# A change to a kernel

A Trainium2 kernel in raw Bass. Each change is traced through the code before it is run; then its result is given, and at the end why.

## The inputs

From the reference program:

~~~python
kernel_name = 'mk_xattn_ffn_d2_seqx_r4_8f97bb'
~~~

The reference program's inputs, by name, type and shape:

~~~text
x: float32 [32, 128, 256]
ctx_1024: float32 [32, 128, 256]
itok_BxS2_0_31: int32 [32, 128]
mask_BxS2_ff1: float32 [32, 128]
L0_xattn_Wq: float32 [256, 256]
L0_xattn_bq: float32 [256]
L0_xattn_Wk: float32 [256, 256]
L0_xattn_bk: float32 [256]
L0_xattn_Wv: float32 [256, 256]
L0_xattn_bv: float32 [256]
L0_xattn_Wo: float32 [256, 256]
L0_xattn_bo: float32 [256]
L0_ffn_router_w: float32 [8, 256]
L0_ffn_w1: float32 [8, 1024, 256]
L0_ffn_w2: float32 [8, 256, 1024]
L0_ffn_expert_scale: float32 [8]
L1_xattn_Wq_c: float32 [256, 256]
L1_xattn_bq_c: float32 [256]
L1_xattn_Wk_s: float32 [256, 256]
L1_xattn_bk_s: float32 [256]
L1_xattn_Wv_s: float32 [256, 256]
L1_xattn_bv_s: float32 [256]
L1_xattn_Wq_s: float32 [256, 256]
L1_xattn_bq_s: float32 [256]
L1_xattn_Wk_c: float32 [256, 256]
L1_xattn_bk_c: float32 [256]
L1_xattn_Wv_c: float32 [256, 256]
L1_xattn_bv_c: float32 [256]
L1_xattn_Wg: float32 [256, 512]
L1_xattn_bg: float32 [256]
L1_ffn_Wg: float32 [256, 8]
L1_ffn_bg: float32 [8]
L1_ffn_W1: float32 [8, 256, 1024]
L1_ffn_W2: float32 [8, 256, 1024]
L1_ffn_W3: float32 [8, 1024, 256]
~~~

## The kernel

This version passes the check below. Parts that the changes do not touch are left out, as marked.

~~~python
from contextlib import ExitStack
import concourse.bass as bass
import concourse.mybir as mybir
ALU = mybir.AluOpType
ACT = mybir.ActivationFunctionType
AX = mybir.AxisListType
F32, F16, I32, U32 = mybir.dt.float32, mybir.dt.float16, mybir.dt.int32, mybir.dt.uint32
P = 128
NB = 32
D = 256
DC = D // P
HEADS, HD = 16, 16
GH = 4
NG = HEADS // GH
E = 8
F = 1024
FC = F // P
T = NB * P
# ... lines 19 to 23 left out
SPARE0 = E * REGION0
DUMP0 = SPARE0 + P
CAP = int(T / E * 1.25)
SPARE1 = E * CAP
CBLK = CAP // P
# ... lines 29 to 32 left out
def cols(ap, n):
    return ap.unsqueeze(2).to_broadcast([ap.shape[0], ap.shape[1], n])
def build(nc, a, out):
    with ExitStack() as ctx:
        SHARED, WEIGHTS, WORK = 14 * 1024, E * CH0 * 2 * F * 2, 67424
# ... lines 38 to 50 left out
        sb = region(0, SHARED)
        owned = []
        def sem(name):
            s = nc.alloc_semaphore(name=name)
            owned.append(s)
            return s
        psem = sem
# ... lines 58 to 66 stand in the diff
        tri16 = sb("tri16", [P, P], F16)
        ones16 = sb("ones16", [P, P], F16)
        iota8 = sb("iota8", [P, E])
        regions = sb("region", [P, 2, E])
# ... lines 71 to 78 left out
        psum = ctx.enter_context(nc.psum_tensor("psum", [P, 8, 512], F32))
# ... lines 80 to 84 left out
        rstd2 = sb("rstd2", [P, 2, 2])
        xn = sb("xn", [P, D])
        xnT = sb("xnT", [P, DC, P])
        xn2 = sb("xn2", [P, 2, D])
# ... lines 89 to 95 stand in the diff
        def tile(t, b):
            return t[b * P:(b + 1) * P, :] if isinstance(b, int) else t[bass.ds(b * P, P), :]
        def row(t, b):
            return (t[b:b + 1, :] if isinstance(b, int) else t[bass.ds(b, 1), :]).to_broadcast([P, t.shape[1]])
# ... lines 100 to 108 left out
        def due(v):
            return not isinstance(v, int) or v > 0
# ... lines 111 to 116 left out
        def load_sems(name):
            return [sem(f"{name}_p{i}") for i in range(2)]
        def loads(b, p, m=1):
            return 16 * m + (b - p) * 8 * m
# ... lines 121 to 127 stand in the diff
        x3_st, row_st = load_sems("x3_st"), sem("row_st")
        A_WORK = 61184
# ... lines 130 to 135 left out
        f_ld, turn_done, turn_out, col_done, col_out, fold_done, fold_out = sem("f_load"), *(psem(f"f_{n}") for n in (
# ... lines 137 to 185 left out
        def first_attention():
            work = region(SHARED + WEIGHTS, A_WORK)
            stage = work("stage", [P, 2, F])
            def sa(name, shape, dt=F32):
                return work(name, shape, dt)
# ... lines 191 to 197 left out
            RB = 2
# ... lines 199 to 226 left out
            RG = 4
# ... lines 228 to 232 left out
            gslot, gsidx = sa("gslot", [P, RG * 2]), sa("gsidx", [P, 4, RG * 2], U32)
# ... lines 234 to 242 left out
            x1_st, xs_st, stage_ld = load_sems("x1_st"), load_sems("xs_st"), load_sems("stage_ld")
# ... lines 244 to 260 left out
            cnt_done, cnt_read, slot_steps, slot_ready, slots_kept = (psem(n) for n in (
                "cnt_done", "cnt_read", "slot_steps", "slot_ready", "slots_kept"))
            d8_ready, e8_ready, prob_ready, sec_ready, w_steps, w_ready = (psem(n) for n in (
                "d8_ready", "e8_ready", "prob_ready", "sec_ready", "w_steps", "w_ready"))
            GROUPS = [(b, RG) for b in range(0, NB - 2 * RG, RG)] + [(b, 2) for b in range(NB - 2 * RG, NB - RG, 2)]
            SINGLE = len(GROUPS)
            WGROUPS = GROUPS + [(NB - RG, RG)]
            GROUPS = GROUPS + [(b, 1) for b in range(NB - RG, NB)]
            group_of = {}
# ... lines 270 to 274 left out
            def last_of(b):
                if not inside(b):
                    return None
                g, j, n = group_of[b]
                return g if j == n - 1 else None
# ... lines 280 to 283 left out
            def place(g):
                first, n = GROUPS[g]
# ... lines 286 to 289 left out
            def scattered(g, p):
                return sum(32 * GROUPS[i][1] for i in range(g + 1) if i % 4 == p)
            def nth(b):
                return 16 * (b // 2 + 1)
            def a_sync(sp):
# ... lines 295 to 325 left out
                def store_n(b):
                    if inside(b):
                        sp.wait_ge(xn2_ready, b + 1)
                        sp.dma_start(tile(xs[0], b), xn2[:, b % 2, :]).then_inc(xs_st[b % 2], 16)
# ... lines 330 to 339 left out
                load_ctx(1)
# ... lines 341 to 349 stand in the diff
                load_ctx(2)
# ... lines 351 to 353 left out
                for b in range(NB + 3):
# ... lines 355 to 365 left out
                    if b > 0:
# ... lines 367 to 373 stand in the diff
                sp.sem_inc(a_left, 1)
            def a_pool(pool):
                bound = pool.to_reg(SPARE0 - 1)
# ... lines 377 to 380 left out
                pool.affine_select(out=ident[:, :], in_=ident[:, :], compare_op=ALU.not_equal, fill=1.0, base=0,
                                   pattern=[[-1, P]], channel_multiplier=1)
                pool.affine_select(out=ident16[:, :], in_=ident16[:, :], compare_op=ALU.not_equal, fill=1.0, base=0,
                                   pattern=[[-1, P]], channel_multiplier=1).then_inc(ident_ready, 1)
                pool.affine_select(out=tri16[:, :], in_=tri16[:, :], compare_op=ALU.is_ge, fill=0.0, base=0,
                                   pattern=[[1, P]], channel_multiplier=-1)
# ... lines 387 to 393 stand in the diff
                pool.iota(prow[:, :], pattern=[[P, BLOCKS0]], base=0, channel_multiplier=0, allow_small_or_imprecise_dtypes=True)
                pool.iota(pcol[:, :], pattern=[[0, 1]], base=0, channel_multiplier=1, allow_small_or_imprecise_dtypes=True)
                pool.iota(regions[:, 0, :], pattern=[[REGION0, E]], base=-1, channel_multiplier=0, allow_small_or_imprecise_dtypes=True)
                pool.iota(regions[:, 1, :], pattern=[[CAP, E]], base=-1 - SPARE1, channel_multiplier=0, allow_small_or_imprecise_dtypes=True)
# ... lines 398 to 440 left out
                def scatter(b, k):
                    g, j, n = group_of[b]
                    if j == 0 and k == 0:
                        pool.wait_ge(slot_ready, g + 1)
                    at = 2 * j + k
                    pool.indirect_dma_start(ids[0], bass.IndirectOffsetOnAxis(ap=gsidx[:, g % 4, at:at + 1], axis=0),
                                            pairs[:, b, :], None, bounds_check=bound, oob_is_err=False).then_inc(scat[g % 4], 16)
# ... lines 448 to 455 left out
                turn = {}
# ... lines 457 to 463 left out
                pool.tensor_tensor(qbias[:, :, :], cols(bq[:, :], 2), rows(qscale[:, :], DC), ALU.mult).then_inc(qb_ready, 1)
                norm1(2)
                norm1(3)
# ... lines 467 to 473 stand in the diff
                        mask(b + 1)
                    for c in turn.get(b, ())[0:1]:
                        scatter(*c)
# ... lines 477 to 482 left out
                for p in range(4):
                    pool.wait_ge(scat[p], scattered(len(GROUPS) - 1, p))
            def a_act(act):
# ... lines 486 to 492 left out
                act.dma_start(bvc[:, :], a["L0_bv"].rearrange("(c p) -> p c", p=P), allow_slow_non_contiguous=True).then_inc(a_const, 16)
# ... lines 494 to 627 left out
            def a_pe(pe):
# ... lines 629 to 634 left out
                def penalty(b, r, n):
                    seg = slice(b % RB * P, (b % RB + 1) * P)
                    first, second = (code[32 * r:32 * r + n, (b // RB) % 2, i, seg] for i in range(2))
# ... lines 638 to 1054 left out
        N_B = BLOCKS0
        def first_experts():
            work = region(SHARED + WEIGHTS, STAGED + 41 * 1024)
            stage = work("b_tables", [P, 2, F])
            def sa(name, shape, dt=F32):
                return work("b_" + name, shape, dt)
# ... lines 1061 to 1067 left out
            NX, NT = 6, 4
# ... lines 1069 to 1084 left out
            def nth(j, n=2):
                return 16 * (j // n + 1)
            def inside(j):
                return 0 <= j < N_B
            def b_pool(pool, clear, scaled):
# ... lines 1090 to 1097 left out
                def gather(j):
                    if inside(j):
                        if due(j - NX + 1):
                            pool.wait_ge(xlo_ready, j - NX + 1)
                            pool.wait_ge(down_done, j - NX + 1)
                        pool.wait_ge(i_ld[j % NX], nth(j, NX))
                        pool.indirect_dma_start(xg[:, j % NX, :], None, xs[0], bass.IndirectOffsetOnAxis(ap=gi[:, j % NX, 0:1], axis=0)
                                                ).then_inc(g_ld[j % NX], 16)
# ... lines 1106 to 1292 left out
        def second_attention():
            early, in_tables = region(SHARED + WEIGHTS + STAGED + 41 * 1024, A_WORK - STAGED - 41 * 1024), region(SHARED + WEIGHTS, STAGED)
            work = region(SHARED, 44 * 1024)
            def sa(name, shape, dt=F32):
                return work("c_" + name, shape, dt)
# ... lines 1298 to 1304 left out
            gi = se("gi", [P, NB, 2], U32)
# ... lines 1306 to 1315 left out
            both = sa("both", [P, 2, 2, DC, P])
# ... lines 1317 to 1333 stand in the diff
                "tsp", "tcp", "tso", "tco", "vsp", "vcp", "vs", "vc"))
            s_done, m_steps, m_ready, e_done, p_steps, p_ready, tp_done, pT_ready = (psem(f"c_{n}") for n in (
                "s", "ms", "m", "e", "ps", "p", "tp", "pT"))
            pv_done, both_ready, gate_done, th_ready, r_steps, r_ready, back_done, x3_ready = (psem(f"c_{n}") for n in (
                "pv", "both", "gate", "th", "rs", "r", "back", "x3"))
            n2_steps, n2_stat, n2_rstd, xn2_ready, x2t_done, x2T_ready, lg_done, top_steps, top_done = (psem(f"c_{n}") for n in (
                "n2s", "n2stat", "n2rstd", "xn2", "x2t", "x2T", "lg", "tops", "top"))
            d_ready, ge_ready, hot_steps, hot_ready, cnt_done, cnt_read, slot_steps, slot_ready, w_steps, w_ready = (psem(f"c_{n}") for n in (
                "d", "ge", "hots", "hot", "cnt", "cntr", "slots", "slot", "ws", "w"))
            GROUPS = [(b, RG) for b in range(0, NB - RG, RG)] + [(NB - 4, 2), (NB - 2, 1), (NB - 1, 1)]
            group_of = {}
# ... lines 1345 to 1349 left out
            def last_of(b):
                if not inside(b):
# ... lines 1352 to 1359 stand in the diff
            def load_weights(eng, i):
                loads_ = [(wvc[:, :, 0:D], a["L1_Wv_c"]), (wvs[:, :, 0:D], a["L1_Wv_s"])]
                loads_ += [(wg[:, :, :], a["L1_Wg"]), (wr[:, :, :], a["L1_router"])]
                loads_ += [(bg[:, :], a["L1_bg"])]
                loads_ += [(bv[:, d, 0:D], a[f"L1_{n}"].partition_broadcast(P)) for d, n in enumerate(("bvc", "bvs"))]
                assert len(loads_) == NL
                if i == 0:
                    eng.wait_ge(a_cleared, 1)
                if i < NL:
                    eng.dma_start(*loads_[i]).then_inc(c_const, 16)
            def scaled(pool):
                pool.wait_ge(c_const, 16 * NL)
                pool.wait_ge(col_out, 1)
                for k, wt in enumerate((wvc, wvs)):
# ... lines 1374 to 1379 stand in the diff
                    if due(b - 5):
# ... lines 1381 to 1387 left out
            def first_rows(sp):
                sp.wait_ge(a_cleared, 1)
# ... lines 1390 to 1396 stand in the diff
                        sp.dma_start(tile(out, b), xnew[:, b % 2, :]).then_inc(x3_st[b % 2], 16)
# ... lines 1398 to 1404 stand in the diff
                        first_weights(sp)
                    load_x1(sp, b + 3)
# ... lines 1407 to 1419 stand in the diff
                            pool.wait_ge(c_cast, 1)
                        if due(b - 1):
                            pool.wait_ge(x2_ready, b - 1)
                        for k in range(2):
                            pool.indirect_dma_start(yg[:, b % 2, k, :], None, ys_d, bass.IndirectOffsetOnAxis(ap=gi[:, b, k:k + 1], axis=0)
                                                    ).then_inc(yg_ld[b % 2], 16)
# ... lines 1426 to 1436 left out
                def norm2(b):
                    if inside(b):
# ... lines 1439 to 1443 left out
                        pool.wait_ge(n2_rstd, b * 3 + 1)
# ... lines 1445 to 1484 stand in the diff
                act.wait_ge(fold_out, 2)
# ... lines 1486 to 1580 left out
            def c_pe(pe):
# ... lines 1582 to 1678 left out
                def logits(b):
                    if inside(b):
                        pe.wait_ge(x2T_ready, b + 1)
                        if due(b):
# ... lines 1683 to 1696 stand in the diff
                        o = psum[:, 7, cum + (j + 1) * E:cum + n * E].rearrange("p (j e) -> p j e", e=E)
# ... lines 1698 to 1707 left out
                for b in range(NB + 3):
# ... lines 1709 to 1716 left out
                    logits(b - 2)
# ... lines 1718 to 1724 stand in the diff
                def add_experts(b):
                    if inside(b):
                        x, rw = x6[:, b % 6, :], routew[:, b, :]
                        dve.wait_ge(yg_ld[b % 2], 2 * nth(b))
                        dve.wait_ge(x_ld[b % 6], nth(b, 6))
# ... lines 1730 to 1740 left out
                def softmax(b):
                    if inside(b):
# ... lines 1743 to 1748 left out
                        dve.tensor_tensor(mneg[:, :], q, mtop[:, :], ALU.subtract).then_inc(m_ready, 1)
# ... lines 1750 to 1809 left out
                def hots(g):
                    first, n = GROUPS[g]
                    dve.wait_ge(top_done, first + n)
                    if due(g):
# ... lines 1814 to 1819 stand in the diff
                    dve.wait_ge(hot_steps, 2 * g + 1)
                    dve.tensor_tensor(ghot[:, 0:2 * n, :], rows(iota8[:, :], 2 * n), cols(gidxf[:, 0:2 * n], E), ALU.is_equal).then_inc(hot_steps, 1)
                    dve.wait_ge(hot_steps, 2 * g + 2)
                    pick = ghot[:, 0:2 * n, :].rearrange("p (j k) e -> p j k e", k=2)
# ... lines 1824 to 1840 stand in the diff
                    dve.wait_ge(cnt_done, g + 1)
                    if due(g):
                        dve.wait_ge(cnt_read, g)
# ... lines 1844 to 1846 left out
                    dve.tensor_tensor(carry[:, :], psum[:, 7, tot:tot + E], carry[:, :], ALU.add).then_inc(cnt_read, 1)
                def slots_out(g):
                    first, n = GROUPS[g]
# ... lines 1850 to 1855 left out
                    dve.tensor_tensor(gjunk[:, 0:2 * n, :].rearrange("p (j k) e -> p j k e", k=2), ghot[:, 0:2 * n, :].rearrange("p (j k) e -> p j k e", k=2),
                                      gat[:, 0:n, :].unsqueeze(2).to_broadcast([P, n, 2, E]), ALU.mult).then_inc(slot_steps, 1)
                    dve.wait_ge(slot_steps, m + 4)
                    dve.tensor_reduce(gslot[:, 0:2 * n], gjunk[:, 0:2 * n, :], AX.X, ALU.add).then_inc(slot_steps, 1)
# ... lines 1860 to 1868 stand in the diff
                vc_out(0)
                for b in range(NB + 3):
                    softmax(b)
                    g = last_of(b - 3)
# ... lines 1873 to 1881 left out
                    if g is not None and last_of(b - 2) is not None:
                        slots_out(g)
                    top(b - 2)
                    if last_of(b - 2) is not None:
# ... lines 1886 to 1893 stand in the diff
        RING = 4
        assert NQ + CBLK == 8 and PIECES[-1][1] == P
        def second_experts():
# ... lines 1897 to 1905 stand in the diff
            sg = sa("sg", [P, 2, CAP])
# ... lines 1907 to 1913 stand in the diff
            up_done, silu_done, h_ready, hhi, hlo, down_done, y_ready = (psem(f"d_{n}") for n in (
                "up", "silu", "h", "hhi", "hlo", "down", "y"))
            LAST = E * FC - 1
            last_hi, last_lo, last_down = psem("d_lasthi"), psem("d_lastlo"), psem("d_lastdown")
            def turned(e, k):
                return psum[:, NQ + k, 0:2 * P] if e == 0 else psum[:, NQ - 1, 2 * P:4 * P]
            def is_unit(u):
# ... lines 1921 to 1928 stand in the diff
                        sp.wait_ge(wlo, u - 1)
                    sp.dma_start(wst[:, fc % 2, :], chunk(a["L1_w"], u)).then_inc(w_ld[fc % 2], 16)
# ... lines 1931 to 1965 stand in the diff
                        pool.wait_ge(row_st, 16 * CBLK * e)
                    pool.indirect_dma_start(rowsum[:, k, :], None, out, offsets(e, k),
                                            bounds_check=last_row, oob_is_err=False).then_inc(row_ld, 16)
                def store_rows(e, k):
# ... lines 1970 to 1975 stand in the diff
                for e in range(E):
                    for k in range(CBLK):
                        pool.wait_ge(up_done, NQ * (e * FC + k + 3))
# ... lines 1979 to 1982 left out
                pool.wait_ge(row_st, 16 * CBLK * E)
            def d_pe(pe):
                def transpose_x(e, p, k):
                    pe.wait_ge(g_ld[p][k], 16 * (e // 2 + 1))
                    if e > 0:
                        pe.wait_ge(xlo, CBLK * e + k)
                    for c in range(DC):
                        i = pe.transpose(turned(e, k)[:, c * P:(c + 1) * P], xg[:, p, k, c * P:(c + 1) * P], ident[:, :])
                    i.then_inc(tx_done, 1)
                def up(e, p, fc, q):
# ... lines 1993 to 1996 left out
                    if fc == 0:
                        pe.wait_ge(xlo, CBLK * e + min(2 * q + 2, CBLK))
# ... lines 1999 to 2041 left out
            def d_act(act):
# ... lines 2043 to 2078 left out
                def high_piece(q):
                    at, n = PIECES[q]
                    act.wait_ge(h_ready, NQ * LAST + q + 1)
# ... lines 2082 to 2090 left out
            def d_dve(dve):
                def low_w(u, fc):
                    if is_unit(u):
                        dve.wait_ge(whi, u + 1)
                        dve.scalar_tensor_tensor(out=w16[:, fc % RING, 1, :], in0=wst[:, fc % 2, :], scalar=W_SCALE, in1=w16[:, fc % RING, 0, :],
# ... lines 2096 to 2101 stand in the diff
                                             op0=ALU.mult, op1=ALU.subtract).then_inc(xlo, 1)
                def hidden(u, fc, q):
                    at, n = PIECES[q]
                    dve.wait_ge(silu_done, NQ * u + q + 1)
# ... lines 2106 to 2109 left out
                def low_h(u, fc):
                    dve.wait_ge(hhi, u + 1)
                    dve.tensor_tensor(h16[:, fc % 2, 1, :], hf[:, fc % 2, :], h16[:, fc % 2, 0, :], ALU.subtract).then_inc(hlo, 1)
                def low_piece(q):
                    at, n = PIECES[q]
                    p = (FC - 1) % 2
                    dve.wait_ge(last_hi, q + 1)
# ... lines 2117 to 2132 stand in the diff
                        u = e * FC + fc
                        for q in range(NQ):
# ... lines 2135 to 2148 left out
                for k in range(CBLK):
                    low_x(0, 0, k)
# ... lines 2151 to 2170 stand in the diff
                a_pool(pool)
                b_pool(pool, a_clear, c_scaled)
                c_pool(pool)
# ... lines 2174 to 2182 left out
            def _(pe):
# ... lines 2184 to 2186 left out
                c_pe(pe)
                d_pe(pe)
            @block.vector
# ... lines 2190 to 2196 stand in the diff
    from concourse import bacc
    from concourse.bass_utils import run_bass_kernel_spmd
# ... lines 2199 to 2235 left out
~~~

## The check

Each version is built for the chip and then run in the instruction-level simulator with its race detector on. The run must end, and the outputs must be finite and agree with the reference within bounds. A version can fail by a data race, a semaphore race, a deadlock, NaN or inf, wrong values, a read of memory that it has not written, or a refusal by the build. The simulator fills memory that was never written with NaN and refuses most reads of bytes that still belong to an earlier tile.

## Change 1, to the kernel above

~~~diff
--- before.py
+++ after.py
@@ -58,9 +58,9 @@
         dram = lambda name, shape: nc.dram_tensor("dram_" + name, shape, F32, kind="Internal").ap()
         def dram_ids(name, n, k):
             return nc.dram_tensor("dram_" + name, (n, k), I32, kind="Internal").ap()
-        xs = [dram(f"normed{l}", (T + 1, D)) for l in range(2)]
+        xs = [dram(f"normed{l}", (T + 1, D + l * E)) for l in range(2)]
         ys_d = dram("expert_rows0", (BLOCKS0 * P, D))
-        ids = [dram_ids("ids0", SPARE0 + P, 2), dram_ids("ids1", SPARE1, 2)]
+        ids = [dram_ids("ids0", SPARE0 + P, 2)]
         xnew = sb("xnew", [P, 2, D])
         ident = sb("ident", [P, P])
         ident16 = sb("ident16", [P, P], F16)
@@ -89,7 +89,7 @@
         xn2T = sb("xn2T", [P, DC, P])
         lg = sb("lg", [P, E])
         ghot = sb("ghot", [P, 2, 8, E])
-        tokens = sb("tokens", [P, NB], I32)
+        iota128, code1 = sb("iota128", [P, P]), sb("code1", [P, NB])
         k128, jrow, prow, pcol = sb("k128", [P, NB]), sb("jrow", [P, BLOCKS0]), sb("prow", [P, BLOCKS0]), sb("pcol", [P, 1])
         etab, ypos = sb("etab", [P, BLOCKS0], I32), sb("ypos", [P, BLOCKS0], U32)
         s_const = sem("const_loaded")
@@ -121,7 +121,7 @@
         arena = region(SHARED, WEIGHTS)("arena", [P, E * CH0 * 2 * F], F16)
         STAGED = 2 * F * 4
         brief = region(SHARED + WEIGHTS - 20480, 20480)
-        zrow, no_token = brief("zrow", [P, D]), brief("no_token", [P, 2 * (SPARE0 + P) // P], I32)
+        zrow, no_token = brief("zrow", [P, D + E]), brief("no_token", [P, 2 * (SPARE0 + P) // P], I32)
         x1, x2 = dram("x1", (T, D)), dram("x2", (T, D))
         a_left, a_cleared = sem("a_left"), sem("a_cleared")
         scat = [sem(f"a_scat{i}") for i in range(4)]
@@ -341,9 +341,9 @@
                 sp.wait_ge(code_st, 32)
                 load_rows(0)
                 sp.wait_ge(fill_ready, 1)
-                for d, at in ((xs[0], T), (xs[1], T)):
-                    sp.dma_start(d[at:at + 1, :], zrow[0:1, :]).then_inc(s_const, 16)
-                for t, n in ((ids[0], 2 * (SPARE0 + P)), (ids[1], 2 * SPARE1)):
+                for l in range(2):
+                    sp.dma_start(xs[l][T:T + 1, :], zrow[0:1, 0:D + l * E]).then_inc(s_const, 16)
+                for t, n in ((ids[0], 2 * (SPARE0 + P)),):
                     sp.dma_start(t.rearrange("(p n) a -> p (n a)", p=P), no_token[:, 0:n // P]).then_inc(s_const, 16)
                 load_stage(0)
                 load_rows(1)
@@ -367,7 +367,7 @@
                         load_stage(b + 1)
                     store(b - 2)
                     store_n(b - 3)
-                sp.wait_ge(s_const, 64)
+                sp.wait_ge(s_const, 48)
                 for p in range(2):
                     sp.wait_ge(x1_st[p], nth(NB - 2 + p))
                     sp.wait_ge(xs_st[p], nth(NB - 2 + p))
@@ -387,7 +387,6 @@
                 pool.iota(no_token[:, :], pattern=[[0, 2 * (SPARE0 + P) // P]], base=T, channel_multiplier=0)
                 pool.memset(zrow[:, :], 0.0).then_inc(fill_ready, 1)
                 pool.iota(iota8[:, :], pattern=[[1, E]], base=0, channel_multiplier=0, allow_small_or_imprecise_dtypes=True)
-                pool.iota(tokens[:, :], pattern=[[P, NB]], base=0, channel_multiplier=1)
                 pool.iota(pairs[:, :, :], pattern=[[P, NB], [0, 2]], base=0, channel_multiplier=1)
                 pool.iota(k128[:, :], pattern=[[P, NB]], base=0, channel_multiplier=0, allow_small_or_imprecise_dtypes=True)
                 pool.iota(jrow[:, :], pattern=[[1, BLOCKS0]], base=0, channel_multiplier=0, allow_small_or_imprecise_dtypes=True)
@@ -467,7 +466,7 @@
                 mask(0)
                 mask(1)
                 pool.wait_ge(bo_ready, 1)
-                pool.wait_ge(s_const, 64)
+                pool.wait_ge(s_const, 48)
                 for b in range(NB + 5):
                     norm2(b - 2)
                     if b > 0:
@@ -1317,17 +1316,23 @@
             th = sa("th", [P, 2, DC, P])
             dif = sa("dif", [P, DC, P])
             res = sa("res", [P, DC, P])
-            RG, NS = 4, 5
+            RG = 4
             gtop, gidx, gidxf = sa("gtop", [P, RG, 8]), sa("gidx", [P, RG, 8], U32), sa("gidxf", [P, RG * 2])
             gd, ge, gz = sa("gd", [P, RG]), sa("ge", [P, RG]), sa("gz", [P, RG])
             ghot, gjunk = sa("ghot", [P, RG * 2, E]), sa("gjunk", [P, RG * 2, E])
             ghots16 = sa("ghots16", [P, RG, E], F16)
             gcum, gat = sa("gcum", [P, RG, E]), sa("gat", [P, RG, E])
             gslot = sa("gslot", [P, RG * 2])
-            gsidx, gsidw = sa("gsidx", [P, NS, RG * 2], U32), sa("gsidw", [P, NS, RG * 2, 2], I32)
+            gsidx = sa("gsidx", [P, 3, RG * 2], U32)
+            prow_i, prow_f = sa("prow_i", [P, 3, 2, RG * 2], U32), sa("prow_f", [P, 3, 2, RG * 2])
+            hotp, hott = sa("hotp", [P, RG, 2, P], F16), sa("hott", [P, RG, 2, E * CBLK], F16)
+            tabsum, tabneg, tabnone = (sa(n, [P, E * CBLK]) for n in ("tabsum", "tabneg", "tabnone"))
+            gw2, gwx, gwd = sa("gw2", [P, RG * 2]), sa("gwx", [P, RG * 2, E]), sa("gwd", [P, 2, RG, E])
             c_const, c_cast = sem("c_const"), psem("c_cast")
             yg_ld, x_ld, ctx_ld = load_sems("c_gather"), [sem(f"c_row{i}") for i in range(6)], load_sems("c_ctx")
-            xs_st, scat = load_sems("c_xs_st"), [sem(f"c_scat{i}") for i in range(NS)]
+            xs_st, wd_st = load_sems("c_xs_st"), load_sems("c_wd_st")
+            split_steps, split_ready, hot1_ready, tab_done, tab_read, dense_steps, dense_ready, dec_steps = (psem(f"c_{n}") for n in (
+                "splits", "split", "hot1", "tab", "tabr", "denses", "dense", "dec"))
             x2_steps, x2_ready, n1_stat, n1_rstd, xn_ready, xt_done, xnT_ready = (psem(f"c_{n}") for n in (
                 "x2s", "x2", "n1stat", "n1rstd", "xn", "xt", "xnT"))
             ts_done, tc_done, ts_out, tc_out, vs_done, vc_done, vs_ready, vc_ready = (psem(f"c_{n}") for n in (
@@ -1352,8 +1357,14 @@
                     return None
                 g, j, n = group_of[b]
                 return g if j == n - 1 else None
-            def scattered(g):
-                return sum(32 * GROUPS[i][1] for i in range(g + 1) if i % NS == g % NS)
+            def made_in(b):
+                if b < NB - 2 * RG:
+                    return b + RG + 3
+                return NB - 1 if b < NB - RG else max(b + 3, NB)
+            TABLES = [(b, RG) for b in range(0, NB - RG, RG)] + [(NB - 4, 2), (NB - 2, 2)]
+            TAB = 256
+            def table_in(t):
+                return RG * t + 11 if t < 6 else NB + t - 6
             def nth(b, n=2):
                 return 16 * (b // n + 1)
             NL = 7
@@ -1374,6 +1385,10 @@
                     pool.tensor_copy(wt[:, :, D:D + 1].rearrange("p c a -> p (c a)"), consts[:, 2 * k:2 * k + 2])
                 pool.tensor_copy(bv[:, :, D:D + 1].rearrange("p d a -> p (d a)"), consts[:, 4:6])
                 pool.tensor_copy(gi[:, :, :], slots[:, :, :])
+                pool.iota(iota128[:, :], pattern=[[1, P]], base=0, channel_multiplier=0, allow_small_or_imprecise_dtypes=True)
+                for k in range(2):
+                    pool.iota(code1[:, k * NB // 2:(k + 1) * NB // 2], pattern=[[P, NB // 2]], base=(1 if k else -T // 2), channel_multiplier=1,
+                              allow_small_or_imprecise_dtypes=True)
                 pool.tensor_scalar(bg[:, :], bg[:, :], 0.5, None, ALU.mult).then_inc(c_cast, 1)
             def load_x1(sp, b):
                 if inside(b):
@@ -1390,7 +1405,7 @@
                 for b in range(2):
                     load_ctx(sp, b)
                     load_x1(sp, b)
-            def c_sync(sp, first_weights):
+            def c_sync(sp, first_weights, next_weights):
                 def store(b):
                     if inside(b):
                         sp.wait_ge(x3_ready, b + 1)
@@ -1398,7 +1413,12 @@
                 def store_n(b):
                     if inside(b):
                         sp.wait_ge(xn2_ready, b + 1)
-                        sp.dma_start(tile(xs[1], b), xn2[:, b % 2, :]).then_inc(xs_st[b % 2], 16)
+                        sp.dma_start(tile(xs[1], b)[:, 0:D], xn2[:, b % 2, :]).then_inc(xs_st[b % 2], 16)
+                def store_w(g):
+                    first, n = GROUPS[g]
+                    sp.wait_ge(dense_ready, g + 1)
+                    sp.dma_start(xs[1][first * P:(first + n) * P, D:D + E].rearrange("(j p) e -> p j e", p=P), gwd[:, g % 2, 0:n, :]
+                                 ).then_inc(wd_st[g % 2], 16)
                 load_x1(sp, 2)
                 for b in range(NB + 2):
                     if b == NB:
@@ -1407,13 +1427,16 @@
                     load_ctx(sp, b + 2)
                     store_n(b - 2)
                     store(b - 1)
+                    if last_of(b - 4) is not None:
+                        store_w(last_of(b - 4))
+                next_weights(sp)
+                store_w(len(GROUPS) - 2)
+                store_w(len(GROUPS) - 1)
                 for p in range(2):
                     sp.wait_ge(x3_st[p], nth(NB - 2 + p))
                     sp.wait_ge(xs_st[p], nth(NB - 2 + p))
-                for p in range(NS):
-                    sp.wait_ge(scat[p], scattered(len(GROUPS) - NS + (p - len(GROUPS)) % NS))
+                    sp.wait_ge(wd_st[p], nth(len(GROUPS) - 2 + p))
             def c_pool(pool):
-                bound = pool.to_reg(SPARE1 - 1)
                 def gather(b):
                     if inside(b):
                         if b == 0:
@@ -1445,40 +1468,15 @@
                         pool.tensor_tensor(rstd2[:, p, 0:1], rstd2[:, p, 0:1], minus_half[:, :], ALU.pow).then_inc(n2_rstd, 1)
                         pool.wait_ge(n2_rstd, b * 3 + 2)
                         pool.tensor_scalar(rstd2[:, p, 1:2], mv2[:, p, 0:1], rstd2[:, p, 0:1], -1.0, ALU.mult, ALU.mult).then_inc(n2_rstd, 1)
-                def scatter(b, k):
-                    g, j, n = group_of[b]
-                    if j == 0 and k == 0:
-                        pool.wait_ge(slot_ready, g + 1)
-                        pool.wait_ge(w_ready, g + 1)
-                    at = 2 * j + k
-                    pool.indirect_dma_start(ids[1], bass.IndirectOffsetOnAxis(ap=gsidx[:, g % NS, at:at + 1], axis=0),
-                                            gsidw[:, g % NS, at, :], None, bounds_check=bound, oob_is_err=False).then_inc(scat[g % NS], 16)
-                turn = {}
-                at = 0
-                for b in range(NB):
-                    g, j, n = group_of[b]
-                    for k in range(2):
-                        at = max(at, b - j + n + 3)
-                        if len(turn.get(at, ())) == (2 if at < NB - 3 else 4):
-                            at += 1
-                        turn.setdefault(at, []).append((b, k))
-                assert max(turn) == NB + 3
                 gather(0)
                 gather(1)
                 norm1(0)
                 gather(2)
                 norm1(1)
-                for b in range(NB + 4):
+                for b in range(NB + 2):
                     norm2(b - 2)
-                    for c in turn.get(b, ()):
-                        scatter(*c)
                     norm1(b + 2)
                     gather(b + 3)
-                for p in range(2):
-                    pool.wait_ge(x3_st[p], nth(NB - 2 + p))
-                    pool.wait_ge(xs_st[p], nth(NB - 2 + p))
-                for p in range(NS):
-                    pool.wait_ge(scat[p], scattered(len(GROUPS) - NS + (p - len(GROUPS)) % NS))
             def c_act(act):
                 act.wait_ge(a_cleared, 1)
                 act.wait_ge(c_cast, 1)
@@ -1683,14 +1681,32 @@
                             pe.wait_ge(top_done, b)
                         if last_of(b - 1) is not None:
                             pe.wait_ge(cnt_read, last_of(b - 1) + 1)
+                        if tables_made:
+                            pe.wait_ge(tab_read, len(tables_made))
+                        for t in range(len(TABLES) - 1):
+                            if table_in(t) == b + 2:
+                                table(t)
                         for c in range(DC):
                             i = pe.matmul(psum[:, 7, 0:E], xn2T[:, c, :], wr[:, c, :], start=(c == 0), stop=(c == DC - 1))
                         i.then_inc(lg_done, 1)
+                tables_made = []
+                def table(t):
+                    first, n = TABLES[t]
+                    pe.wait_ge(hot1_ready, first + n)
+                    for m in range(n):
+                        for k in range(2):
+                            j = (first + m) % RG
+                            i = pe.matmul(psum[:, 7, TAB:TAB + E * CBLK], hotp[:, j, k, :], hott[:, j, k, :], start=(m == 0 and k == 0),
+                                          stop=(m == n - 1 and k == 1))
+                    i.then_inc(tab_done, 1)
+                    tables_made.append(t)
                 def count(g):
                     n = GROUPS[g][1]
                     pe.wait_ge(hot_ready, g + 1)
                     if due(g):
                         pe.wait_ge(cnt_read, g)
+                    if tables_made:
+                        pe.wait_ge(tab_read, len(tables_made))
                     cum, tot = E, E + RG * E
                     pe.matmul(psum[:, 7, cum:cum + n * E], tri16[:, :], ghots16[:, 0:n, :].rearrange("p j e -> p (j e)"), start=True, stop=(n == 1))
                     for j in range(n - 1):
@@ -1718,7 +1734,10 @@
                     values(b)
                     back(b - 1)
                     transpose_x(b + 2)
-            def c_dve(dve):
+                pe.wait_ge(cnt_read, len(GROUPS))
+                pe.wait_ge(tab_read, len(tables_made))
+                table(len(TABLES) - 1)
+            def c_dve(dve, slot_tokens, ids_ready):
                 dve.wait_ge(a_cleared, 1)
                 dve.wait_ge(c_const, 16 * NL)
                 dve.wait_ge(c_cast, 1)
@@ -1814,6 +1833,7 @@
                         dve.wait_ge(ge_ready, g)
                         dve.wait_ge(cnt_done, g)
                         dve.wait_ge(slot_ready, g)
+                        dve.wait_ge(dense_steps, g)
                     dve.tensor_copy(gidxf[:, 0:2 * n].rearrange("p (j k) -> p j k", k=2), gidx[:, 0:n, 0:2]).then_inc(hot_steps, 1)
                     dve.tensor_tensor(gd[:, 0:n], gtop[:, 0:n, 1:2].rearrange("p j a -> p (j a)"), gtop[:, 0:n, 0:1].rearrange("p j a -> p (j a)"),
                                       ALU.subtract).then_inc(d_ready, 1)
@@ -1824,17 +1844,24 @@
                     dve.tensor_tensor(ghots16[:, 0:n, :], pick[:, :, 0, :], pick[:, :, 1, :], ALU.add).then_inc(hot_ready, 1)
                 def weights_out(g):
                     first, n = GROUPS[g]
-                    to = gsidw[:, g % NS, 0:2 * n, :].rearrange("p (j k) a -> p j k a", k=2)
-                    of = lambda k: to[:, :, k, 1:2].bitcast(F32).rearrange("p j a -> p (j a)")
+                    of = lambda k: gw2[:, 0:2 * n].rearrange("p (j k) -> p j k", k=2)[:, :, k:k + 1].rearrange("p j a -> p (j a)")
                     dve.wait_ge(ge_ready, g + 1)
-                    if due(g - NS + 1):
-                        dve.wait_ge(scat[g % NS], scattered(g - NS))
                     dve.tensor_scalar(gz[:, 0:n], ge[:, 0:n], 1.0, H_SCALE * W_SCALE, ALU.add, ALU.mult).then_inc(w_steps, 1)
-                    dve.tensor_copy(to[:, :, :, 0:1].rearrange("p j k a -> p j (k a)"), cols(tokens[:, first:first + n], 2))
                     dve.wait_ge(w_steps, 2 * g + 1)
+                    if due(g):
+                        dve.wait_ge(dense_steps, g)
                     dve.reciprocal(of(0), gz[:, 0:n]).then_inc(w_steps, 1)
                     dve.wait_ge(w_steps, 2 * g + 2)
                     dve.tensor_tensor(of(1), of(0), ge[:, 0:n], ALU.mult).then_inc(w_ready, 1)
+                    dve.wait_ge(w_ready, g + 1)
+                    if due(g):
+                        dve.wait_ge(dense_ready, g)
+                    dve.tensor_tensor(gwx[:, 0:2 * n, :], ghot[:, 0:2 * n, :], cols(gw2[:, 0:2 * n], E), ALU.mult).then_inc(dense_steps, 1)
+                    dve.wait_ge(dense_steps, g + 1)
+                    if due(g - 1):
+                        dve.wait_ge(wd_st[g % 2], nth(g - 2))
+                    two = gwx[:, 0:2 * n, :].rearrange("p (j k) e -> p j k e", k=2)
+                    dve.tensor_tensor(gwd[:, g % 2, 0:n, :], two[:, :, 0, :], two[:, :, 1, :], ALU.add).then_inc(dense_ready, 1)
                 def places(g):
                     first, n = GROUPS[g]
                     cum, tot = E, E + RG * E
@@ -1860,9 +1887,40 @@
                     dve.wait_ge(slot_steps, m + 5)
                     dve.tensor_scalar(gslot[:, 0:2 * n], gslot[:, 0:2 * n], float(SPARE1), None, ALU.add).then_inc(slot_steps, 1)
                     dve.wait_ge(slot_steps, m + 6)
-                    if due(g - NS + 1):
-                        dve.wait_ge(scat[g % NS], scattered(g - NS))
-                    dve.tensor_copy(gsidx[:, g % NS, 0:2 * n], gslot[:, 0:2 * n]).then_inc(slot_ready, 1)
+                    q, m = g % 3, 2 * g
+                    dve.tensor_copy(gsidx[:, q, 0:2 * n], gslot[:, 0:2 * n]).then_inc(slot_ready, 1)
+                    dve.wait_ge(slot_ready, g + 1)
+                    dve.tensor_scalar(prow_i[:, q, 0, 0:2 * n], gsidx[:, q, 0:2 * n], P - 1, None, ALU.bitwise_and)
+                    dve.tensor_scalar(prow_i[:, q, 1, 0:2 * n], gsidx[:, q, 0:2 * n], 7, None, ALU.logical_shift_right).then_inc(split_steps, 1)
+                    dve.wait_ge(split_steps, g + 1)
+                    dve.tensor_copy(prow_f[:, q, :, 0:2 * n], prow_i[:, q, :, 0:2 * n]).then_inc(split_ready, 1)
+                def one_hots(b):
+                    g, j, n = group_of[b]
+                    q, at = g % 3, b % RG
+                    dve.wait_ge(split_ready, g + 1)
+                    if b >= RG:
+                        dve.wait_ge(tab_done, min(b // RG, len(TABLES) - 2))
+                    for k in range(2):
+                        c = 2 * j + k
+                        dve.tensor_scalar(hotp[:, at, k, :], iota128[:, :], prow_f[:, q, 0, c:c + 1], None, ALU.is_equal)
+                        i = dve.tensor_scalar(hott[:, at, k, :], iota128[:, 0:E * CBLK], prow_f[:, q, 1, c:c + 1], code1[:, b:b + 1],
+                                              ALU.is_equal, ALU.mult)
+                    i.then_inc(hot1_ready, 1)
+                def add_table(t):
+                    dve.wait_ge(tab_done, t + 1)
+                    new = psum[:, 7, TAB:TAB + E * CBLK]
+                    if t == 0:
+                        dve.tensor_copy(tabsum[:, :], new).then_inc(tab_read, 1)
+                    else:
+                        dve.wait_ge(tab_read, t)
+                        dve.tensor_tensor(tabsum[:, :], new, tabsum[:, :], ALU.add).then_inc(tab_read, 1)
+                def decode(slot_tokens, ids_ready):
+                    dve.wait_ge(tab_read, len(TABLES))
+                    dve.scalar_tensor_tensor(out=tabneg[:, :], in0=tabsum[:, :], scalar=0.0, in1=tabsum[:, :], op0=ALU.is_gt, op1=ALU.subtract)
+                    dve.tensor_scalar(tabnone[:, :], tabsum[:, :], 0.0, float(T // 2), ALU.is_equal, ALU.mult).then_inc(dec_steps, 1)
+                    dve.wait_ge(dec_steps, 1)
+                    dve.scalar_tensor_tensor(out=slot_tokens, in0=tabnone[:, :], scalar=float(T // 2), in1=tabneg[:, :], op0=ALU.add, op1=ALU.subtract
+                                             ).then_inc(ids_ready, 1)
                 add_experts(0)
                 vs_out(0)
                 add_experts(1)
@@ -1886,8 +1944,16 @@
                         hots(last_of(b - 2))
                     elif g is not None:
                         slots_out(g)
+                    for t in range(len(TABLES) - 1):
+                        if table_in(t) == b:
+                            add_table(t)
                     residual(b - 1)
-            return c_sync, c_pool, c_act, c_pe, c_dve, load_weights, scaled, first_rows
+                    for c in range(NB):
+                        if made_in(c) == b:
+                            one_hots(c)
+                add_table(len(TABLES) - 1)
+                decode(slot_tokens, ids_ready)
+            return c_sync, c_pool, c_act, c_pe, c_dve, load_weights, scaled, first_rows, (xs_st, wd_st, len(GROUPS))
         PIECES = [(at, min(2 * P, CAP - at)) for at in range(0, CAP, 2 * P)]
         NQ = len(PIECES)
         UW = 2 * DC * P + D
@@ -1897,9 +1963,9 @@
             work = region(SHARED + 44 * 1024, WEIGHTS - 44 * 1024)
             def sa(name, shape, dt=F32):
                 return work("d_" + name, shape, dt)
-            slot_ids = sa("slot_ids", [P, E * CBLK, 2], I32)
             gi = sa("gi", [P, E * CBLK], I32)
-            xg = sa("xg", [P, 2, CBLK, D])
+            wt = sa("wt", [P, E * CBLK])
+            xg = sa("xg", [P, 2, CBLK, D + E])
             xT = sa("xT", [P, 2, 2, DC, CAP], F16)
             wst = sa("wst", [P, 2, UW])
             w16 = sa("w16", [P, RING, 2, UW], F16)
@@ -1907,7 +1973,7 @@
             hf = sa("hf", [P, 2, CAP])
             h16 = sa("h16", [P, 2, 2, CAP], F16)
             rowsum = sa("rowsum", [P, CBLK, D])
-            d_ids, d_idx, w_ld = load_sems("d_ids"), psem("d_idx"), load_sems("d_weights")
+            ids_ready, w_ld = psem("d_ids"), load_sems("d_weights")
             g_ld = [[sem(f"d_gather{p}_{k}") for k in range(CBLK)] for p in range(2)]
             row_ld, d_clear = sem("d_row_load"), psem("d_clear")
             whi, wlo, tx_done, xhi, xlo = (psem(f"d_{n}") for n in ("whi", "wlo", "tx", "xhi", "xlo"))
@@ -1921,8 +1987,6 @@
                 return not isinstance(u, int) or 0 <= u < E * FC
             def is_expert(e):
                 return not isinstance(e, int) or 0 <= e < E
-            def slots_of(e):
-                return slot_ids[:, e * CBLK:(e + 1) * CBLK, :] if isinstance(e, int) else slot_ids[:, bass.ds(e * CBLK, CBLK), :]
             def load_weights(sp, u, fc):
                 if is_unit(u):
                     if due(u - 1):
@@ -1931,35 +1995,26 @@
             def first_weights(sp):
                 for u in range(2):
                     load_weights(sp, u, u)
+            def next_weights(sp):
+                for u in range(2, 4):
+                    load_weights(sp, u, u)
             def d_sync(sp):
-                for i, (first, last) in enumerate(((0, CBLK), (CBLK, E * CBLK))):
-                    sp.dma_start(slot_ids[:, first:last, :], ids[1][first * P:last * P, :].rearrange("(j p) a -> p j a", p=P),
-                                 allow_slow_non_contiguous=True).then_inc(d_ids[i], 16)
                 def body(e, p):
                     for fc in range(FC):
                         load_weights(sp, e * FC + fc + 4, fc)
-                for u in range(2, 4):
-                    load_weights(sp, u, u)
                 for e in range(E):
                     body(e, e % 2)
             def d_pool(pool):
                 last_row = pool.to_reg(T - 1)
                 pool.memset(rowsum[:, :, :], 0.0).then_inc(d_clear, 1)
                 pool.wait_ge(d_clear, 1)
-                for i, (first, last) in enumerate(((0, CBLK), (CBLK, E * CBLK))):
-                    pool.wait_ge(d_ids[i], 16)
-                    pool.tensor_copy(gi[:, first:last], slot_ids[:, first:last, 0:1].rearrange("p k a -> p (k a)")).then_inc(d_idx, 1)
-                    pool.wait_ge(d_idx, i + 1)
-                    if i == 0:
-                        for k in range(CBLK):
-                            pool.indirect_dma_start(xg[:, 0, k, :], None, xs[1], bass.IndirectOffsetOnAxis(ap=gi[:, k:k + 1], axis=0)).then_inc(g_ld[0][k], 16)
                 def offsets(e, k):
                     j = e * CBLK + k
                     return bass.IndirectOffsetOnAxis(ap=gi[:, j:j + 1], axis=0)
                 def gather(e, k):
                     if is_expert(e):
                         if due(e - 1):
-                            pool.wait_ge(tx_done, CBLK * (e - 2) + k + 1)
+                            pool.wait_ge(xlo, CBLK * (e - 2) + k + 1)
                         pool.indirect_dma_start(xg[:, e % 2, k, :], None, xs[1], offsets(e, k)).then_inc(g_ld[e % 2][k], 16)
                 def load_rows(e, k):
                     if k == 0 and due(e):
@@ -1970,6 +2025,14 @@
                     pool.wait_ge(y_ready, CBLK * e + k + 1)
                     pool.indirect_dma_start(out, offsets(e, k), rowsum[:, k, :], None,
                                             bounds_check=last_row, oob_is_err=False).then_inc(row_st, 16)
+                for p in range(2):
+                    pool.wait_ge(xs_st[p], 16 * NB // 2)
+                    pool.wait_ge(wd_st[p], 16 * N_WD // 2)
+                pool.wait_ge(ids_ready, 1)
+                for k in range(CBLK):
+                    gather(0, k)
+                for p in range(2):
+                    pool.wait_ge(x3_st[p], 16 * NB // 2)
                 for k in range(CBLK):
                     pool.wait_ge(up_done, NQ * max(k - 1, 0) + 1)
                     gather(1, k)
@@ -2096,6 +2159,8 @@
                                                  op0=ALU.mult, op1=ALU.subtract).then_inc(wlo, 1)
                 def low_x(e, p, k):
                     dve.wait_ge(xhi, CBLK * e + k + 1)
+                    at = e * CBLK + k
+                    dve.tensor_copy(wt[:, at:at + 1], xg[:, p, k, D + e:D + e + 1])
                     dve.scalar_tensor_tensor(out=xT[:, p, 1, :, k * P:(k + 1) * P],
                                              in0=turned(e, k).rearrange("p (c t) -> p c t", c=DC),
                                              scalar=X_SCALE, in1=xT[:, p, 0, :, k * P:(k + 1) * P],
@@ -2117,16 +2182,15 @@
                     dve.tensor_tensor(h16[:, p, 1, at:at + n], hf[:, p, at:at + n], h16[:, p, 0, at:at + n], ALU.subtract).then_inc(last_lo, 1)
                 def add_rows(e):
                     if is_expert(e):
-                        for i in range(2):
-                            dve.wait_ge(d_ids[i], 16)
                         dve.wait_ge(row_ld, 16 * CBLK * (e + 1))
                         if e < E - 1:
                             dve.wait_ge(down_done, FC * (e + 1))
-                        wt = slots_of(e)[:, :, 1:2].bitcast(F32)
+                        dve.wait_ge(xlo, CBLK * (e + 1))
                         for k in range(CBLK):
+                            at = e * CBLK + k
                             if e == E - 1:
                                 dve.wait_ge(last_down, k + 1)
-                            dve.scalar_tensor_tensor(out=rowsum[:, k, :], in0=psum[:, NQ + k, 0:D], scalar=wt[:, k, :],
+                            dve.scalar_tensor_tensor(out=rowsum[:, k, :], in0=psum[:, NQ + k, 0:D], scalar=wt[:, at:at + 1],
                                                      in1=rowsum[:, k, :], op0=ALU.mult, op1=ALU.add).then_inc(y_ready, 1)
                 def body(e, p):
                     for fc in range(FC):
@@ -2151,20 +2215,20 @@
                 for e in range(E):
                     body(e, e % 2)
                 add_rows(E - 1)
-            return d_sync, d_pool, d_act, d_pe, d_dve, first_weights
+            return d_sync, d_pool, d_act, d_pe, d_dve, first_weights, next_weights, gi[:, :], ids_ready
         a_sync, a_pool, a_act, a_pe, a_dve, a_clear = first_attention()
         a_sems = owned[kept:]
         b_sync, b_pool, b_act, b_pe, b_dve, tables = first_experts()
         for s in a_sems:
             nc.release_semaphore(s)
-        c_sync, c_pool, c_act, c_pe, c_dve, c_weights, c_scaled, c_first_rows = second_attention()
-        d_sync, d_pool, d_act, d_pe, d_dve, d_first_weights = second_experts()
+        c_sync, c_pool, c_act, c_pe, c_dve, c_weights, c_scaled, c_first_rows, (xs_st, wd_st, N_WD) = second_attention()
+        d_sync, d_pool, d_act, d_pe, d_dve, d_first_weights, d_next_weights, d_slot_tokens, d_ids_ready = second_experts()
         with nc.Block() as block:
             @block.sync
             def _(sp):
                 a_sync(sp)
                 b_sync(sp, c_first_rows)
-                c_sync(sp, d_first_weights)
+                c_sync(sp, d_first_weights, d_next_weights)
                 d_sync(sp)
             @block.gpsimd
             def _(pool):
@@ -2190,7 +2254,7 @@
             def _(dve):
                 a_dve(dve, tables)
                 b_dve(dve)
-                c_dve(dve)
+                c_dve(dve, d_slot_tokens, d_ids_ready)
                 d_dve(dve)
 def kernel(**inputs):
     import numpy as np
~~~

### Trace

1. Hunks in order.
- `xs[1]` widens to D+E = 264 columns, and `ids[1]` goes.
- `tokens` goes; `iota128` and `code1` arrive in the shared area (+512 bytes).
- `zrow` is 264 wide; the constant DMAs drop from four to three; `s_const` waits go 64 to 48.
- Part c gets `prow_i`, `prow_f`, `hotp`, `hott`, `tabsum`, `gw2`, `gwx`, `gwd`, `wd_st` and eight compute semaphores; `gsidw` and the `scat` ring go.
- Pool writes `iota128` and `code1` in `scaled`.
- SP gains `store_w` and `next_weights`; Pool loses the scatters and closing waits.
- PE gains `table` in bank 7, columns 256 to 295.
- DVE gains dense weights, slot splitting, `one_hots`, `add_table`, `decode`.
- Part d drops `slot_ids`, adds `wt`, widens `xg`, and gathers wait on `xlo`.

2. Constants: two `xs` rows and one `ids` fill give 3*16 = 48, which both waits use. `xs[0]` keeps D+0 columns.

3. Are the codes exact in F16? CAP = 640, CBLK = 5, SPARE1 = 5120, E*CBLK = 40. Blocks 0..15 give -2048..-1; blocks 16..31 give 1..2048. All are exact in fp16. `decode` computes 2048 + tabnone - (tabsum > 0) + tabsum. Token 0: 2048-2048 = 0. Token 2048 has code 1: 2048-1+1 = 2048. Token 4095: 2048-1+2048 = 4095. Empty: 2048+2048 = 4096 = T, the zero row. A slot at or above 5120 shifts to column 40 or more and matches nothing in `iota128[:, 0:40]`. The arithmetic holds.

4. Layout: `hotp` picks slot & 127 and `hott` picks slot >> 7, so `hotp.T @ hott` puts slot 128j+p at [p, j], matching `gi[:, e*CBLK+k]`. The two pointer scalars, `prow_f` and `code1`, are both fp32 and so share a dtype, as the Trainium skill's page on DVE scalar operands requires of two pointer scalars in one instruction.

5. Schedule. GROUPS are seven of four, then (28,2), (30,1), (31,1), ten in all. TABLES are nine.
- First: `slots_out(0)` at trip 6, blocks 0..3 at trips 7..10, table 0 on PE and DVE at trip 11, needing `hot1_ready` 4.
- Middle: table 5 at trip 31 needs 24; block 23 is made at trip 30.
- Last: blocks 24..27 at 31, after `add_table(5)`; table 6 at 32; blocks 28, 29 at 32; table 7 at 33 needs 30; block 30 at 33, block 31 at 34; table 8 after the loop needs 32.

No table waits on a later DVE trip.

6. Can a ring slot be overwritten early? Block 4 takes `hotp` slot 0 at trip 11 after `tab_done` 1. Block 28 waits for 7, so table 6 has finished. Blocks 30 and 31 use slots 2 and 3 while table 7 reads 0 and 1. `prow_f` index 0 goes from group 6 to group 9: blocks 24..27 finish at trip 31, `add_table(6)` waits on PE's table 6 at 32, and `slots_out(9)` comes at 34. These reuses are ordered.

7. Bank 7 collision: PE issues `table(t)` and then logits at once, without waiting for `tab_read`. Could DVE read the table under those logits? At trip i, DVE runs `top(b - 2)`, which consumes logits i-2, before `add_table`; that logits group is issued after the table, and matmuls complete in program order. The next logits and `count` both wait on `tab_read`. In the other direction, the table is issued after the `top_done` and `cnt_read` waits. The final table waits on `cnt_read` 10 and `tab_read` 8, and `cnt_read` 10 follows `hots(9)`, which waited for every `top_done`. The body of `top` is left out; its `lg_done` wait is inferred from its reading logits. A new start clears has_written bits across the bank, but each earlier group there has finished, and the PSUM page says data stays.

8. Part d puts `turned(0, 4)` in bank NQ+4 = 7. Could it meet `add_table(8)`? PE transposes wait on `g_ld`; that gather waits on `ids_ready`, which follows `tab_read` 9. Closed.

9. Dense weights: `gw2` is rewritten after `dense_steps` g, `gwx` after `dense_ready` g, `ghot` after `dense_steps` g in `hots`. `gwd[g % 2]` waits `nth(g - 2)`: g=2 needs 16, g=8 needs 64 (stores 0,2,4,6), g=9 needs 64 (1,3,5,7). Store g cannot already be in flight on that semaphore. Pool waits for 80 on each parity, five stores each. The place of `weights_out` is left out; `hots(8)` at trip 32 needs `weights_out(7)` issued earlier, and nothing printed contradicts that.

10. Does SP deadlock? `next_weights` waits on `wlo` 1 and 2 before `store_w(8)` and `store_w(9)`. DVE's last waits on stores are 6 and 7, issued in SP's loop at trips 31 and 33, so `c_dve` finishes. `low_w` of units 0 and 1 needs only `first_weights`, loaded at b = NB. The gathers need stores 8 and 9, so a cycle forms only if unit 1 is converted after `low_x(0, 0, k)` on DVE or behind the first expert's evacuation on ACT. Those startup lines are left out; no cycle is shown.

11. Gathers: Pool waits for `xs_st` 256, `wd_st` 80, then `ids_ready`; rows of `out` are touched only after `x3_st` 256. This replaces the removed closing waits. The early `rowsum` memset lies outside the c work area, past SHARED+44K. `gi` is in the same region, written by DVE after PE's c work, which follows PE's part b.

12. `wt` copy reads `xg` after `xhi`, hence after `tx_done` and `g_ld`. Overwriting `xg` for expert e waits `xlo` 5(e-2)+k+1, and the copy precedes that increment on VectorE's strict FIFO. For e=2, k=0 it waits for 1. `add_rows` waits `xlo` 5(e+1), and `wt` columns are never reused. Column D+e holds that token's weight for expert e, zero in row T.

13. `split_steps` follows both integer ops, `dec_steps` follows `tabneg` and `tabnone`, so the later reads are covered. `c_cast` follows the new iotas, and DVE waits on it before `one_hots`.

14. Space: the c area grows by 4192 - 480 = 3712 bytes and d by 160. Totals cannot be formed from the printed lines. Semaphores grow by three net.

15. Forecast: no fault is shown. The riskiest new access is DVE's read of the table in bank 7 beside PE's logits, closed by `top(b - 2)` ahead of `add_table` and by the `tab_read` waits. What remains is the unseen startup order around `next_weights` and the unseen space totals. A pass is expected.

Verdict before the run: it passes the check (chance of passing: 80 in 100).

### Result

The version passed the check.

## Why change 1 passed

A near version deadlocked:

~~~text
DeadlockException: Deadlock detected!
simulate(): machine quiescent with 27 timeline(s) still parked — deadlock:
  core 0 I-2443: parked on SemWait { wait: SyncWait { sync_type: semaphore, id: 101, ant_name: Some("a_left"), wait_mode: sem_ge_imm, wait_value: Some(1), wait_reg: None }, receive_overhead_ns: 8 }
  core 0 I-35700: parked on SemWait { wait: SyncWait { sync_type: semaphore, id: 242, ant_name: Some("b_xhi"), wait_mode: sem_ge_imm, wait_value: Some(1), wait_reg: None }, receive_overhead_ns: 7 }
[cut]
~~~

From that version to this one:

~~~diff
--- before.py
+++ after.py
@@ -368,5 +368,5 @@
                     store(b - 2)
                     store_n(b - 3)
-                sp.wait_ge(s_const, 64)
+                sp.wait_ge(s_const, 48)
                 for p in range(2):
                     sp.wait_ge(x1_st[p], nth(NB - 2 + p))
~~~

The count on `s_const` is where this change could most easily have broken. The change removes `ids[1]`, so `for t, n in ((ids[0], 2 * (SPARE0 + P)),):` issues one fill instead of two. With the two `xs[l][T:T + 1, :]` rows, three DMAs add 3 * 16 = 48. Both waits, in `a_sync` and `a_pool`, must therefore ask for 48, and `sp.wait_ge(s_const, 48)` does.

In the near version only SP's wait still says 64. The semaphore stops at 48, so SP never reaches `sp.sem_inc(a_left, 1)`. The message shows exactly that consequence: one instruction parked on `a_left` with `wait_value: Some(1)`, and another on `b_xhi` at 1. The second is likely downstream in part b. SP's own park on `s_const` is not in the visible text and likely lies in the cut.

The rule comes from the code: a wait must not exceed the sum of the increments that remain. The Trainium skill's DMA page supports the unit, a completed DMA adding 16.

The trace in hindsight. The forecast was right. Step 2 decided it: "3*16 = 48, which both waits use" recounts correctly, although the last step ranked the bank 7 read as riskier. Steps 7, 9, 10 and 14 rested partly on left-out lines: the body of `top`, the place of `weights_out`, the startup order around `next_weights`, and the space totals. The pass settles for the checker that the kernel builds and fits, that no cycle forms around `next_weights`, and that its race detector found no race in bank 7. For the chip these orders are not run.

To carry over. When a change removes a DMA that increments a shared semaphore, recount the total from the increments that remain (here 16 per DMA) and compare it with every wait on that semaphore, on each engine separately.
